# A change to a kernel

A Trainium2 kernel in raw Bass. Each change is traced through the code before it is run; then its result is given, and at the end why.

## The inputs

From the reference program:

~~~python
kernel_name = 'mk_dlrm_tower_d1_rec_r8_5dce54'
~~~

The reference program's inputs, by name, type and shape:

~~~text
dense_ctx: float32 [2048, 16]
ids: int32 [2048, 32]
tbl_0: float32 [1250, 256]
tbl_1: float32 [1000, 256]
tbl_2: float32 [1000, 256]
tbl_3: float32 [1000, 256]
tbl_4: float32 [12500, 256]
tbl_5: float32 [1250, 256]
tbl_6: float32 [1250, 256]
tbl_7: float32 [1000, 256]
tbl_8: float32 [12500, 256]
tbl_9: float32 [1000, 256]
tbl_10: float32 [1250, 256]
tbl_11: float32 [1000, 256]
tbl_12: float32 [12500, 256]
tbl_13: float32 [1000, 256]
tbl_14: float32 [1000, 256]
tbl_15: float32 [1000, 256]
tbl_16: float32 [12500, 256]
tbl_17: float32 [12500, 256]
tbl_18: float32 [1250, 256]
tbl_19: float32 [1000, 256]
tbl_20: float32 [1000, 256]
tbl_21: float32 [1000, 256]
tbl_22: float32 [12500, 256]
tbl_23: float32 [1250, 256]
tbl_24: float32 [1250, 256]
tbl_25: float32 [1000, 256]
tbl_26: float32 [1000, 256]
tbl_27: float32 [12500, 256]
tbl_28: float32 [1000, 256]
tbl_29: float32 [12500, 256]
tbl_30: float32 [1000, 256]
tbl_31: float32 [1000, 256]
W_top1: float32 [512, 512]
b_top1: float32 [512]
W_top2: float32 [512, 256]
b_top2: float32 [256]
W_top3: float32 [256, 1]
~~~

## The kernel

This version passes the check below. Lines that stand in the diff are not repeated here, as marked.

~~~python
import concourse.bass as bass
from concourse import mybir
from concourse.alu_op_type import AluOpType as ALU
from contextlib import ExitStack
F32 = mybir.dt.float32
F32R = mybir.dt.float32r
I32 = mybir.dt.int32
U32 = mybir.dt.uint32
ACT = mybir.ActivationFunctionType
P = 128
B = 2048
N = 32
D = 256
C = 16
H1 = 512
H2 = 256
PAIRS = N * (N - 1) // 2
FEAT = PAIRS + C
PAIR_AT = [r * (2 * N - r - 1) // 2 for r in range(N)]
KD = D // P
KF = FEAT // P
K1 = H1 // P
K2 = H2 // P
SELECTED = (26, 28, 30, 31)
NM = len(SELECTED)
NG = N - NM
ORDER = [f for f in range(N) if f not in SELECTED] + list(SELECTED)
VM = 1000
KV = -(-VM // P)
# ... lines 30 to 39 stand in the diff
GROUPS = B // GROUP
SPG = GROUP // STEP
BPG = GROUP // SPB
# ... lines 43 to 78 stand in the diff
    return plan
# ... lines 80 to 92 stand in the diff
            return stack.enter_context(nc.sbuf_tensor(name, shape, dt))
        def ps(name, cols=512):
            return stack.enter_context(nc.psum_tensor(name, [P, cols], F32))
        def sem(name):
            return stack.enter_context(nc.semaphore(name))
        ids_sb = sb("ids_sb", [P, STEPS * TILES], I32)
        base_sb = sb("base_sb", [P, TILES])
        ident_sb = sb("ident_sb", [P, P])
        chunk_row_sb = sb("chunk_row_sb", [P, KV])
        ids_m_sb = sb("ids_m_sb", [P, 2, NM, LOT], I32)
        ctx_sb = sb("ctx_sb", [P, GROUPS, SPB, C])
        w1_sb = sb("w1_sb", [P, KF, H1])
        b1_sb = sb("b1_sb", [P, K1])
        w2_sb = sb("w2_sb", [P, K1, H2])
        b2_sb = sb("b2_sb", [P, K2])
        w3_sb = sb("w3_sb", [P, K2])
        row_at = sb("row_at", [P, 2, TILES], U32)
        rows = sb("rows", [P, 2, TILES, D])
        rows_t = sb("rows_t", [P, 2, 2, KD, STEP * N], F32R)
        tab_hi = sb("tab_hi", [P, NM, KV, D], F32R)
        tab_lo = sb("tab_lo", [P, NM, KV, D], F32R)
        hot = sb("hot", [P, HOTS, LOT], F32R)
        sel_t = sb("sel_t", [P, 2, KD, NM, LOT])
        gram = sb("gram", [P, N, BPG])
        turned_m = sb("turned_m", [P, SPB, N, N])
# ... lines 118 to 127 stand in the diff
        four_ps = [gram_ps[i][:, j * 512:(j + 1) * 512] for i in range(2) for j in range(2)]
        dense_ps = ps("dense_ps")
        sel_ps = ps("sel_ps")[:, :].rearrange("p (k s) -> p k s", k=KD)
        ids_in, ids_rest_in, ident_in = sem("ids_in"), sem("ids_rest_in"), sem("ident_in")
        tab_in = [sem(f"tab_in{f}") for f in range(NM)]
        chunk_row_in, consts_in = sem("chunk_row_in"), sem("consts_in")
        ids_m_in = [sem(f"ids_m_in{i}") for i in range(2)]
        staged = sem("staged")
        slots_taken = sem("slots_taken")
        landed = [sem(f"landed{i}") for i in range(2 * BANKS)]
# ... lines 138 to 144 stand in the diff
        split_hi, split_lo = sem("split_hi"), sem("split_lo")
        hot_done = sem("hot_done")
        sel_done = sem("sel_done")
        sel_kept = sem("sel_kept")
        full = [sem(f"full{i}") for i in range(2)]
        done = [sem(f"done{i}") for i in range(2)]
        paired = sem("paired")
        stored = sem("stored")
        block = stack.enter_context(nc.Block())
# ... lines 154 to 174 stand in the diff
            sp.dma_start(w2_sb[:, :, :], w2.rearrange("(k p) n -> p k n", p=P)).then_inc(consts_in, 16)
# ... lines 176 to 207 stand in the diff
                if c == 0:
                    for k in range(KD):
                        pe.wait_ge(kept_lo[k], n + BANKS)
                if not isinstance(n, int) or n >= 2:
                    pe.wait_ge(gram_kept, n - 1)
                for b in range(BPU):
                    for k in range(KD):
                        at = (c * BPU + b) * P
                        last = nc.tensor.matmul(
                            gram_ps[c][:, b * 2 * P:(b + 1) * 2 * P].rearrange("p (h x) -> p h x", h=2),
                            rows_t[:, par, 0, k, at:at + P], rows_t[:, par, :, k, at:at + P],
                            start=(k == 0), stop=(k == KD - 1))
# ... lines 220 to 230 stand in the diff
                        rows_v = V_LAST if v == KV - 1 else P
                        for tab in (tab_hi, tab_lo):
                            last = nc.tensor.matmul(
                                sel_ps[:, k, :], tab[0:rows_v, f, v, k * P:(k + 1) * P],
                                hot[0:rows_v, c, :], start=(v == 0 and k == 0 and tab is tab_hi),
                                stop=(v == KV - 1 and k == KD - 1 and tab is tab_lo))
                last.then_inc(sel_done, 1)
# ... lines 238 to 259 stand in the diff
                        last = nc.tensor.transpose(bank[0:end, c * P:(c + 1) * P],
                                                   gram[:, j, 0:end], ident_sb[:, :])
                elif kind == "t2":
                    pe.wait_ge(paired, d * 8 + PAIRED[n])
                    k = KF - 1 - n
                    for c in range(SPB):
                        last = nc.tensor.transpose(bank[:, c * P:c * P + end],
# ... lines 267 to 290 stand in the diff
                    if not (isinstance(g, int) and g == GROUPS - 1 and i == SPG - 1):
# ... lines 292 to 313 stand in the diff
                group(g, plan_of(g))
            group(GROUPS - 1, plan_of(GROUPS - 1))
            for kind, n in late_plan():
# ... lines 317 to 340 stand in the diff
                    place, _, hi_lo = own_of(gram, gram_ps, c, s, first_block)
                    last = nc.vector.tensor_tensor(place, hi_lo, place, ALU.add)
                last.then_inc(gram_kept, 1)
            def build_hot(chunk, lot, par):
# ... lines 345 to 355 stand in the diff
                    for fill in range(max(0, n - 1), n + 1):
                        emptied(dve.wait_ge, done, d, fill)
                    for r in range(N - 4 * (n + 1), N - 4 * n):
                        if r < N - 1:
                            last = nc.vector.tensor_tensor(
                                feat[blocks, :, PAIR_AT[r]:PAIR_AT[r] + N - 1 - r],
# ... lines 362 to 392 stand in the diff
                        dense(kind, n, d, part, d if part is WHOLE else GROUPS - 1)
                    keep_gram(c, g * UPG + u, u * BPU)
# ... lines 395 to 424 stand in the diff
                group(g, plan_of(g))
            group(GROUPS - 1, plan_of(GROUPS - 1))
            for kind, n in late_plan():
# ... lines 428 to 441 stand in the diff
                    place, hi_hi, _ = own_of(gram, gram_ps, c, s, first_block)
# ... lines 443 to 460 stand in the diff
                    last = nc.scalar.copy(*features_of(feat_t, bank, n, blocks, cols))
                elif kind == "l1":
                    last = nc.scalar.activation(h1[:, n, 0:cols], bank[:, 0:cols], ACT.Relu,
                                                bias=b1_sb[:, n:n + 1])
                elif kind == "l2":
                    last = nc.scalar.activation(h2[:, n, 0:cols], bank[:, 0:cols], ACT.Relu,
                                                bias=b2_sb[:, n:n + 1])
                else:
                    if not isinstance(d, int) or d > 0:
                        act.wait_ge(stored, d * 16)
                    last = nc.scalar.copy(y_sb[0:1, 0:cols].rearrange("p (b s) -> p s b", s=SPB),
                                          bank[0:1, 0:cols].rearrange("p (s b) -> p s b", s=SPB))
                last.then_inc(done[1], 1)
                if kind == "l3":
                    emptied(act.wait_ge, done, d, fill)
                    act.dma_start(y[:, bass.ds(g * GROUP + part[0] * SPB, cols)],
                                  y_sb[:, 0:cols]).then_inc(stored, 16)
            def group(g, plan):
                for u in range(UPG):
# ... lines 480 to 486 stand in the diff
                    for kind, n, d, part in plan.get(u, ()):
# ... lines 488 to 511 stand in the diff
                group(g, plan_of(g))
            group(GROUPS - 1, plan_of(GROUPS - 1))
# ... lines 514 to 519 stand in the diff
    at = slice(s * N, (s + 1) * N)
# ... lines 521 to 532 stand in the diff
    j0 = N - 4 * (n + 1)
    return (turned_m[blocks, :, j0:j0 + 4, :],
            bank[blocks, :].rearrange("p (j s i) -> p s j i", j=4, s=SPB))
def features_of(feat_t, bank, n, blocks, cols):
    return (feat_t[:, KF - 1 - n, 0:cols].rearrange("p (s b) -> p s b", s=SPB),
            bank[:, :].rearrange("p (s b) -> p s b", s=SPB)[:, :, blocks])
def kernel(dense_ctx, ids, W_top1, b_top1, W_top2, b_top2, W_top3, **tables):
    import numpy as np
# ... lines 541 to 557 stand in the diff
        "w1": np.asarray(W_top1)[w1_rows],
        "b1": np.ascontiguousarray(np.asarray(b_top1).reshape(K1, P).T),
        "w2": np.asarray(W_top2),
        "b2": np.ascontiguousarray(np.asarray(b_top2).reshape(K2, P).T),
        "w3": np.ascontiguousarray(np.asarray(W_top3).reshape(K2, P).T),
    }
    nc = bacc.Bacc("TRN2", target_bir_lowering=False, num_devices=1)
    args = [nc.dram_tensor(n, a.shape, mybir.dt.from_np(a.dtype), kind="ExternalInput").ap()
            for n, a in arrays.items()]
    y = nc.dram_tensor("y", (1, B), F32, kind="ExternalOutput").ap()
    dlrm_tower(nc, *args, y)
    result = run_bass_kernel_spmd(nc, [arrays], core_ids=[0])
    return result.results[0]["y"].reshape(B, 1)
~~~

## The check

Each version is built for the chip and then run in the instruction-level simulator with its race detector on. The run must end, and the outputs must be finite and agree with the reference within bounds. A version can fail by a data race, a semaphore race, a deadlock, NaN or inf, wrong values, a read of memory that it has not written, or a refusal by the build. The simulator fills memory that was never written with NaN and refuses most reads of bytes that still belong to an earlier tile.

## Change 1, to the kernel above

~~~diff
--- before.py
+++ after.py
@@ -30,10 +30,11 @@
 V_LAST = VM - (KV - 1) * P
 STEP = 32
 FPG = P // STEP
-TILES = NG // FPG
+TILES = N // FPG
 STEPS = B // STEP
-BANK = [4, TILES - 4]
-BANKS = len(BANK)
+BANKS = 2
+TPB = TILES // BANKS
+BANK = [TPB, NG // FPG - TPB]
 SPB = P // N
 BPU = STEP // SPB // BANKS
 GROUP = 512
@@ -43,36 +44,42 @@
 UPG = SPG * BANKS
 LOT = 256
 LOTS = B // LOT
+SPL = LOT // STEP
+ALL_ROUNDS = SPL // 2
 UPL = UPG * LOT // GROUP
 HOTS = KV // 2
 PIECES = NM * 2
 WHOLE, EARLY, LATE = (0, BPG), (0, 96), (96, 32)
-FILL = {"t1": 0, "t2": 8, "l1": 12, "l2": 16, "l3": 19}
-FILLS = (9, 10)
+FILL = {"t1": 0, "t2": 8, "l1": 12, "l2": 16, "l3": 18}
+FILLS = (4, 15)
 INSIDE = 100
-DENSE_PLAN = ([("t1", n, INSIDE) for n in range(8)] + [("pair", n, n) for n in range(8)]
-              + [("t2", k, 8 + k) for k in range(4)] + [("l1", m, 12 + 2 * m) for m in range(4)]
-              + [("l2", 0, 20), ("l2", 1, 21), ("l3", 0, 23)])
-EARLY_PLAN = ([("t1", n, INSIDE + 24) for n in range(8)] + [("pair", n, 24 + n // 4) for n in range(8)]
-              + [("t2", k, 26 + k // 2) for k in range(4)]
-              + [("l1", m, 28 + m // 2) for m in range(4)]
-              + [("l2", 0, 30), ("l2", 1, 30), ("l3", 0, 31)])
-SELECT_AT = [1, 3, 5, 7, 9, 11, 13, 14]
+def run_plan(t1, pairs, t2, l1, l2, l3):
+    return ([("t1", n, INSIDE + t1) for n in range(8)] + [("pair", n, u) for n, u in enumerate(pairs)]
+            + [("t2", n, u) for n, u in enumerate(t2)]
+            + [("l1" + "ab"[h % 2], h // 2, u) for h, u in enumerate(l1)]
+            + [("l2" + "ab"[h % 2], h // 2, u) for h, u in enumerate(l2)] + [("l3", 0, l3)])
+DENSE_PLAN = run_plan(0, [0, 1, 1, 2, 2, 3, 3, 4], [4, 4, 6, 6], [8, 10, 12, 14, 16, 18, 20, 22],
+                      [24, 26, 28, 30], 31)
+FINAL_PLAN = run_plan(0, [0, 1, 1, 2, 2, 3, 3, 4], [4, 4, 6, 6], [8, 8, 10, 10, 12, 12, 14, 14],
+                      [16, 16, 17, 17], 19)
+EARLY_PLAN = run_plan(24, [24, 24, 24, 24, 24, 25, 25, 25], [25, 25, 26, 26],
+                      [27, 27, 28, 28, 29, 29, 30, 30], [30, 30, 31, 31], 31)
+SELECT_AT = [1, 3, 5, 7, 9, 11, 13, 15]
 PAIRED = [8 - max(r for r in range(N) if PAIR_AT[r] <= (KF - 1 - n) * P) // 4 for n in range(KF)]
 def plan_of(g):
     last = isinstance(g, int) and g == GROUPS - 1
     pieces = []
-    if not isinstance(g, int) or g > 0:
-        pieces += [(k, n, u, g - 1, WHOLE) for k, n, u in DENSE_PLAN]
+    if isinstance(g, int) and g == 0:
+        pieces += [("split", f, max(0, SELECT_AT[2 * f] - 3), 1, 0) for f in range(NM)]
+    else:
+        pieces += [(k, n, u, g - 1, WHOLE) for k, n, u in (FINAL_PLAN if last else DENSE_PLAN)]
     if last:
         pieces += [(k, n, u, g, EARLY) for k, n, u in EARLY_PLAN]
     for half in range(1 if last else 2):
         lot = g * 2 + half + 1
         for p, at in enumerate(SELECT_AT):
             pieces.append(("sel", p, half * UPL + at, lot, half))
-            for c in range(HOTS):
-                unit = SELECT_AT[p - 1] if p and c < HOTS // 2 else at - 1
-                pieces.append(("hot", p * HOTS + c, half * UPL + unit, lot, half))
+            pieces += [("hot", p * HOTS + c, half * UPL + at - 1, lot, half) for c in range(HOTS)]
     plan = {}
     for kind, n, unit, d, part in sorted(pieces, key=lambda x: x[0] == "hot"):
         plan.setdefault(unit, []).append((kind, n, d, part))
@@ -80,13 +87,17 @@
 def late_plan():
     steps = [(k, n) for n in range(8) for k in ("t1", "pair")]
     return steps + [(k, n) for k, n, _ in DENSE_PLAN if k not in ("t1", "pair")]
+def owner(fill):
+    return 0 if fill < FILL["t2"] and fill % 2 == 0 else 1
+def count_of(d, fill):
+    return d * FILLS[owner(fill)] + ((fill // 2 if fill < FILL["t2"] else fill - FILL["t2"] + 4) + 1)
 def units_until(d, part):
     if part is WHOLE:
         return d * UPG + UPG
     return (GROUPS - 1) * UPG + (part[0] + part[1]) // BPU
 def emptied(wait, done, d, fill):
-    wait(done[fill % 2], d * FILLS[fill % 2] + (fill // 2 + 1))
-def dlrm_tower(nc, table, ids, base, ident, tab_m, ids_m, chunk_row, ctx_rows, w1, b1, w2, b2, w3, y):
+    wait(done[owner(fill)], count_of(d, fill))
+def dlrm_tower(nc, table, ids, base, ident, ids_m, chunk_row, ctx_rows, w1, b1, w2, b2, w3, y):
     stack = ExitStack()
     with stack:
         def sb(name, shape, dt=F32):
@@ -118,10 +129,12 @@
         flat = turned_m[:, :, :, :].rearrange("p s j i -> p (s j i)")
         h1 = flat[:, 0:K1 * GROUP].rearrange("p (k n) -> p k n", k=K1)
         h2 = flat[:, K1 * GROUP:(K1 + K2) * GROUP].rearrange("p (k n) -> p k n", k=K2)
-        tab_raw = [t.rearrange("p (f c d) -> p f c d", f=2, c=KV)
-                   for t in (gram[:, :, :].rearrange("p a b -> p (a b)"), flat)]
         feat = sb("feat", [P, SPB, FEAT])
         feat_t = sb("feat_t", [P, KF, GROUP])
+        tab_raw = [flat[:, 0:KV * D], flat[:, KV * D:2 * KV * D],
+                   feat_t[:, :, :].rearrange("p k n -> p (k n)"),
+                   sel_t[:, 0, :, :, :].rearrange("p k f s -> p (k f s)")]
+        tab_raw = [t.rearrange("p (c d) -> p c d", c=KV) for t in tab_raw]
         y_sb = sb("y_sb", [1, GROUP])
         turn_ps = [ps(f"turn_ps{k}") for k in range(KD)]
         gram_ps = [ps(f"gram_ps{i}", 1024) for i in range(2)]
@@ -138,7 +151,6 @@
         turned = [sem(f"turned{k}") for k in range(KD)]
         kept_hi = [sem(f"kept_hi{k}") for k in range(KD)]
         kept_lo = [sem(f"kept_lo{k}") for k in range(KD)]
-        first_hi, first_lo = sem("first_hi"), sem("first_lo")
         multiplied = sem("multiplied")
         half_kept = sem("half_kept")
         gram_kept = sem("gram_kept")
@@ -154,21 +166,22 @@
         @block.sync
         def _(sp):
             early = 2 * TILES
-            def load_ids_m(lot, par):
+            def load_ids_m(lot, par=None):
+                par = lot % 2 if par is None else par
                 sp.dma_start(ids_m_sb[:, par, :, :],
                              ids_m[:, bass.ds(lot * LOT, LOT)].partition_broadcast(P)
                              ).then_inc(ids_m_in[par], 16)
             sp.dma_start(ids_sb[:, 0:early], ids[:, 0:early]).then_inc(ids_in, 16)
+            sp.dma_start(ids_sb[:, early:], ids[:, early:]).then_inc(ids_rest_in, 16)
+            load_ids_m(1)
             for f in range(NM):
-                sp.dma_start(tab_raw[f // 2][:, f % 2, 0:KV - 1, :],
-                             tab_m[f, 0:(KV - 1) * P, :].rearrange("(c p) d -> p c d", p=P)
+                first = table.shape[0] - (NM - f) * VM
+                sp.dma_start(tab_raw[f][:, 0:KV - 1, :],
+                             table[first:first + (KV - 1) * P, :].rearrange("(c p) d -> p c d", p=P)
                              ).then_inc(tab_in[f], 16)
-                sp.dma_start(tab_raw[f // 2][0:V_LAST, f % 2, KV - 1, :], tab_m[f, (KV - 1) * P:VM, :]
+                sp.dma_start(tab_raw[f][0:V_LAST, KV - 1, :], table[first + (KV - 1) * P:first + VM, :]
                              ).then_inc(tab_in[f], 16)
-                if f == 0:
-                    load_ids_m(0, 0)
-            load_ids_m(1, 1)
-            sp.dma_start(ids_sb[:, early:], ids[:, early:]).then_inc(ids_rest_in, 16)
+            load_ids_m(2)
             sp.dma_start(ctx_sb[:, :, :, :],
                          ctx_rows.rearrange("(g t) (s c) -> t g s c", t=BPG, c=C)).then_inc(consts_in, 16)
             sp.dma_start(w1_sb[:, :, :], w1.rearrange("(k p) n -> p k n", p=P)).then_inc(consts_in, 16)
@@ -176,32 +189,43 @@
             sp.dma_start(b1_sb[:, :], b1).then_inc(consts_in, 16)
             sp.dma_start(b2_sb[:, :], b2).then_inc(consts_in, 16)
             sp.dma_start(w3_sb[:, :], w3).then_inc(consts_in, 16)
-            with sp.Fori(1, GROUPS) as g:
-                for par in range(2):
-                    sp.wait_ge(hot_done, g * (2 * PIECES * HOTS) + (par - 1) * (PIECES * HOTS))
-                    load_ids_m(g * 2 + par, par)
+            with sp.Fori(1, GROUPS - 1) as g:
+                for lot in range(1, 3):
+                    sp.wait_ge(hot_done, g * (2 * PIECES * HOTS) + (lot - 2) * (PIECES * HOTS))
+                    load_ids_m(g * 2 + lot, lot % 2)
+            sp.wait_ge(hot_done, (LOTS - 3) * (PIECES * HOTS))
+            load_ids_m(LOTS - 1)
         @block.gpsimd
         def _(pool):
-            with pool.Fori(0, STEPS // 2) as r:
+            def gather(r, bank):
                 for par in range(2):
                     for c in range(BANKS):
                         pool.wait_ge(staged, r * (2 * BANKS) + (par * BANKS + c + 1))
                         pool.sem_inc(slots_taken, 1)
-                        for t in range(4 * c, 4 * c + BANK[c]):
+                        for t in range(TPB * c, TPB * c + bank[c]):
                             nc.gpsimd.indirect_dma_start(
                                 out=rows[:, par, t, :], out_offset=None, in_=table,
                                 in_offset=bass.IndirectOffsetOnAxis(ap=row_at[:, par, t:t + 1], axis=0),
                             ).then_inc(landed[par * BANKS + c], 16)
+            with pool.Fori(0, ALL_ROUNDS) as r:
+                gather(r, [TPB] * BANKS)
+            with pool.Fori(ALL_ROUNDS, STEPS // 2) as r:
+                gather(r, BANK)
         @block.tensor
         def _(pe):
             def turn(par, c, rnd, n):
-                pe.wait_ge(landed[par * BANKS + c], rnd * (16 * BANK[c]) + 16 * BANK[c])
+                tiles = bank_tiles(rnd, c)
+                if tiles == BANK[c]:
+                    pe.wait_ge(landed[par * BANKS + c],
+                               rnd * (16 * BANK[c]) + 16 * (BANK[c] + ALL_ROUNDS * (TPB - BANK[c])))
+                else:
+                    pe.wait_ge(landed[par * BANKS + c], (rnd + 1) * (16 * TPB))
                 for k in range(KD):
                     if not isinstance(n, int) or n > 0:
                         pe.wait_ge(kept_lo[k], n)
-                    for t in range(BANK[c]):
+                    for t in range(tiles):
                         last = nc.tensor.transpose(turn_ps[k][:, t * P:(t + 1) * P],
-                                                   rows[:, par, 4 * c + t, k * P:(k + 1) * P],
+                                                   rows[:, par, TPB * c + t, k * P:(k + 1) * P],
                                                    ident_sb[:, :])
                     last.then_inc(turned[k], 1)
             def multiply(par, c, n):
@@ -220,11 +244,11 @@
                 last.then_inc(multiplied, 1)
             def select(piece, lot):
                 f, half = divmod(piece, 2)
-                pe.wait_ge(hot_done, lot * (PIECES * HOTS) + (piece + 1) * HOTS)
-                if isinstance(lot, int) and lot == 0 and half == 0:
+                pe.wait_ge(hot_done, lot * (PIECES * HOTS) + (piece + 1 - PIECES) * HOTS)
+                if isinstance(lot, int) and lot == 1 and half == 0:
                     pe.wait_ge(split_lo, 2 * f + 2)
-                if half == 0 and (f or not isinstance(lot, int) or lot):
-                    pe.wait_ge(sel_kept, lot * NM + f)
+                if half == 0 and (f or not isinstance(lot, int) or lot > 1):
+                    pe.wait_ge(sel_kept, lot * NM + (f - NM))
                 for k in range(KD):
                     for c in range(HOTS):
                         v = half * HOTS + c
@@ -238,22 +262,20 @@
             def dense(kind, n, d, part):
                 if kind == "pair":
                     return
+                kind, half = kind[:2], kind[2:]
                 fill = FILL[kind] + n
                 bank = bank_for(four_ps, dense_ps, fill, part)
                 end = part[0] + part[1]
                 cols = SPB * part[1]
                 if kind == "t1" and n == 0:
                     pe.wait_ge(gram_kept, units_until(d, part))
-                if fill > FILL["t2"] and part is not LATE:
-                    emptied(pe.wait_ge, done, d, 17 if kind == "l3" else fill - 1)
-                elif fill >= 4 and (kind == "t1" or part is LATE):
-                    emptied(pe.wait_ge, done, d, fill - 4)
-                elif kind == "t2":
-                    for i in range(2):
-                        if not isinstance(d, int) or d > 0:
-                            pe.wait_ge(done[i], d * FILLS[i])
-                elif not isinstance(d, int) or d > 0:
-                    pe.wait_ge(done[fill % 2], d * FILLS[fill % 2])
+                if half != "b":
+                    if fill > FILL["t2"] and part is not LATE:
+                        emptied(pe.wait_ge, done, d, fill - 1)
+                    elif fill >= 4 and (kind == "t1" or part is LATE):
+                        emptied(pe.wait_ge, done, d, fill - 4)
+                    elif kind == "t2" and (not isinstance(d, int) or d > 0):
+                        pe.wait_ge(done[1], d * FILLS[1])
                 if kind == "t1":
                     for c in range(4):
                         j = N - 4 * (n + 1) + c
@@ -267,24 +289,24 @@
                                                    feat[0:end, c, k * P:(k + 1) * P],
                                                    ident_sb[0:end, 0:end])
                 elif kind == "l1":
-                    emptied(pe.wait_ge, done, d, 10)
-                    emptied(pe.wait_ge, done, d, 11)
-                    for k in range(KF):
+                    if half != "b":
+                        emptied(pe.wait_ge, done, d, FILL["l1"] - 1)
+                    for k in halves(KF, half):
                         last = nc.tensor.matmul(bank[:, 0:cols], w1_sb[:, k, n * P:(n + 1) * P],
                                                 feat_t[:, k, 0:cols], start=(k == 0), stop=(k == KF - 1))
                 elif kind == "l2":
-                    emptied(pe.wait_ge, done, d, 14)
-                    emptied(pe.wait_ge, done, d, 15)
-                    for k in range(K1):
+                    if half != "b":
+                        emptied(pe.wait_ge, done, d, FILL["l2"] - 1)
+                    for k in halves(K1, half):
                         last = nc.tensor.matmul(bank[:, 0:cols], w2_sb[:, k, n * P:(n + 1) * P],
                                                 h1[:, k, 0:cols], start=(k == 0), stop=(k == K1 - 1))
                 else:
-                    emptied(pe.wait_ge, done, d, 16)
-                    emptied(pe.wait_ge, done, d, 17)
+                    emptied(pe.wait_ge, done, d, FILL["l3"] - 1)
                     for k in range(K2):
                         last = nc.tensor.matmul(bank[0:1, 0:cols], w3_sb[:, k:k + 1],
                                                 h2[:, k, 0:cols], start=(k == 0), stop=(k == K2 - 1))
-                last.then_inc(full[fill % 2], 1)
+                if half != "a":
+                    last.then_inc(full[owner(fill)], 1)
             def group(g, plan):
                 for u in range(UPG):
                     i, c = divmod(u, BANKS)
@@ -292,22 +314,20 @@
                         turn((i + 1) % 2, c, g * (SPG // 2) + (i + 1) // 2, g * UPG + (u + BANKS))
                     for kind, n, d, part in plan.get(INSIDE + u, ()):
                         dense(kind, n, d, part)
-                        if n == 7:
-                            emptied(pe.wait_ge, done, d, 6)
-                            emptied(pe.wait_ge, done, d, 7)
+                    for before in range(2):
+                        if INSIDE + u - before in plan:
+                            _, _, d, _ = plan[INSIDE + u - before][0]
+                            for fill in range(4 + 2 * before, 6 + 2 * before):
+                                emptied(pe.wait_ge, done, d, fill)
                     multiply(i % 2, c, g * UPG + u)
                     for kind, n, d, part in plan.get(u, ()):
                         if kind == "sel":
                             select(n, d)
-                        elif kind != "hot":
+                        elif kind not in ("hot", "split"):
                             dense(kind, n, d, part)
             pe.wait_ge(ident_in, 16)
-            for p in range(PIECES):
-                if p == 2:
-                    for c in range(BANKS):
-                        turn(0, c, 0, c)
-                select(p, 0)
-            pe.wait_ge(first_lo, 1)
+            for c in range(BANKS):
+                turn(0, c, 0, c)
             group(0, plan_of(0))
             pe.wait_ge(consts_in, 16 * 6)
             with pe.Fori(1, GROUPS - 1) as g:
@@ -317,24 +337,24 @@
                 dense(kind, n, GROUPS, LATE)
         @block.vector
         def _(dve):
-            def keep_lo(par, c, k):
-                out, src = bank_of(rows_t, turn_ps, par, c, k, 1)
-                hi, _ = bank_of(rows_t, turn_ps, par, c, k, 0)
+            def keep_lo(par, c, k, tiles):
+                out, src = bank_of(rows_t, turn_ps, par, c, k, 1, tiles)
+                hi, _ = bank_of(rows_t, turn_ps, par, c, k, 0, tiles)
                 return nc.vector.tensor_tensor(out, src, hi.bitcast(F32), ALU.subtract)
             def keep_lo_selected(par, i):
                 out, src = selected_of(rows_t, sel_t, par, i, 1)
                 hi, _ = selected_of(rows_t, sel_t, par, i, 0)
                 return nc.vector.tensor_tensor(out, src, hi.bitcast(F32), ALU.subtract)
-            def keep_turned(par, c, n, i, selected=True):
+            def keep_turned(par, c, n, i, tiles):
                 for k in range(KD):
                     dve.wait_ge(kept_hi[k], n + 1)
-                    if k == KD - 1 and c == BANKS - 1 and selected:
+                    if k == KD - 1 and tiles < TPB:
                         keep_lo_selected(par, i)
-                    keep_lo(par, c, k).then_inc(kept_lo[k], 1)
+                    keep_lo(par, c, k, tiles).then_inc(kept_lo[k], 1)
             def stage(par, c, step):
-                nc.vector.tensor_tensor(row_at[:, par, 4 * c:4 * c + BANK[c]],
-                                        ids_sb[:, bass.ds(step * TILES + 4 * c, BANK[c])],
-                                        base_sb[:, 4 * c:4 * c + BANK[c]], ALU.add).then_inc(staged, 1)
+                nc.vector.tensor_tensor(row_at[:, par, TPB * c:TPB * (c + 1)],
+                                        ids_sb[:, bass.ds(step * TILES + TPB * c, TPB)],
+                                        base_sb[:, TPB * c:TPB * (c + 1)], ALU.add).then_inc(staged, 1)
             def keep_gram(c, n, first_block):
                 dve.wait_ge(half_kept, n + 1)
                 for s in range(SPB):
@@ -345,11 +365,17 @@
                 f, v = divmod(chunk, KV)
                 c = v % HOTS
                 if chunk == 0:
-                    dve.wait_ge(ids_m_in[par], (lot - par) * 8 + 16)
-                if c == 0 and (not isinstance(lot, int) or lot or chunk):
-                    dve.wait_ge(sel_done, lot * PIECES + chunk // HOTS)
+                    dve.wait_ge(ids_m_in[par], lot * 8 + par * 8)
+                if c == 0 and (not isinstance(lot, int) or lot > 1 or chunk):
+                    dve.wait_ge(sel_done, lot * PIECES + (chunk // HOTS - PIECES))
                 nc.vector.tensor_scalar(hot[:, c, :], ids_m_sb[:, par, f, :],
                                         chunk_row_sb[:, v:v + 1], None, ALU.is_equal).then_inc(hot_done, 1)
+            def split(f):
+                for v, (chunks, valid) in enumerate(((slice(0, KV - 1), P), (slice(KV - 1, KV), V_LAST))):
+                    dve.wait_ge(split_hi, 2 * f + v + 1)
+                    nc.vector.tensor_tensor(
+                        tab_lo[0:valid, f, chunks, :], tab_raw[f][0:valid, chunks, :],
+                        tab_hi[0:valid, f, chunks, :].bitcast(F32), ALU.subtract).then_inc(split_lo, 1)
             def dense(kind, n, d, part, g):
                 blocks = slice(part[0], part[0] + part[1])
                 if kind == "pair":
@@ -362,31 +388,21 @@
                                 turned_m[blocks, :, r, r + 1:N], turned_m[blocks, :, r + 1:N, r], ALU.add)
                     last.then_inc(paired, 1)
                     return
-                fill = FILL[kind] + n
-                if fill % 2:
+                fill = FILL[kind[:2]] + n
+                if owner(fill) != 0:
                     return
-                bank = bank_for(four_ps, dense_ps, fill, part)
-                cols = SPB * part[1]
-                dve.wait_ge(full[0], d * FILLS[0] + (fill // 2 + 1))
-                if kind == "t1":
-                    if n == 0:
-                        nc.vector.tensor_copy(feat[blocks, :, PAIRS:FEAT], ctx_sb[blocks, g, :, :])
-                    last = nc.vector.tensor_copy(*columns_of(turned_m, bank, n, blocks))
-                elif kind == "t2":
-                    last = nc.vector.tensor_copy(*features_of(feat_t, bank, n, blocks, cols))
-                elif kind == "l1":
-                    last = nc.vector.tensor_scalar(h1[:, n, 0:cols], bank[:, 0:cols],
-                                                   b1_sb[:, n:n + 1], 0.0, ALU.add, ALU.max)
-                else:
-                    last = nc.vector.tensor_scalar(h2[:, n, 0:cols], bank[:, 0:cols],
-                                                   b2_sb[:, n:n + 1], 0.0, ALU.add, ALU.max)
-                last.then_inc(done[0], 1)
+                dve.wait_ge(full[0], count_of(d, fill))
+                if n == 0:
+                    nc.vector.tensor_copy(feat[blocks, :, PAIRS:FEAT], ctx_sb[blocks, g, :, :])
+                nc.vector.tensor_copy(*columns_of(turned_m, bank_for(four_ps, dense_ps, fill, part), n,
+                                                  blocks)).then_inc(done[0], 1)
             def group(g, plan):
                 last_group = isinstance(g, int) and g == GROUPS - 1
                 for u in range(UPG):
                     i, c = divmod(u, BANKS)
                     if not (last_group and i == SPG - 1):
-                        keep_turned((i + 1) % 2, c, g * UPG + (u + BANKS), (i + 1) % SPG)
+                        keep_turned((i + 1) % 2, c, g * UPG + (u + BANKS), (i + 1) % SPG,
+                                    step_tiles(g, i + 1, c))
                     if not (last_group and i + 3 >= SPG):
                         stage((i + 1) % 2, c, g * SPG + (i + 3))
                     for kind, n, d, part in plan.get(INSIDE + u, ()):
@@ -395,30 +411,19 @@
                     for kind, n, d, part in plan.get(u, ()):
                         if kind == "hot":
                             build_hot(n, d, (part + 1) % 2)
+                        elif kind == "split":
+                            split(n)
                         elif kind != "sel":
                             dense(kind, n, d, part, d if part is WHOLE else GROUPS - 1)
             dve.wait_ge(ids_in, 32)
             for par in range(2):
                 nc.vector.tensor_tensor(row_at[:, par, :], ids_sb[:, par * TILES:(par + 1) * TILES],
                                         base_sb[:, :], ALU.add).then_inc(staged, BANKS)
+            dve.wait_ge(ids_rest_in, 16)
+            for c in range(BANKS):
+                keep_turned(0, c, c, 0, TPB)
+                stage(0, c, 2)
             dve.wait_ge(chunk_row_in, 16)
-            for p in range(PIECES):
-                f, half = divmod(p, 2)
-                if p == 3:
-                    dve.wait_ge(ids_rest_in, 16)
-                    for c in range(BANKS):
-                        keep_turned(0, c, c, 0, selected=False)
-                        stage(0, c, 2)
-                if half == 0:
-                    for v, (chunks, valid) in enumerate(((slice(0, KV - 1), P), (slice(KV - 1, KV), V_LAST))):
-                        dve.wait_ge(split_hi, 2 * f + v + 1)
-                        nc.vector.tensor_tensor(
-                            tab_lo[0:valid, f, chunks, :], tab_raw[f // 2][0:valid, f % 2, chunks, :],
-                            tab_hi[0:valid, f, chunks, :].bitcast(F32), ALU.subtract).then_inc(split_lo, 1)
-                for c in range(HOTS):
-                    build_hot(p * HOTS + c, 0, 0)
-            dve.wait_ge(first_hi, 1)
-            keep_lo_selected(0, 0).then_inc(first_lo, 1)
             dve.wait_ge(consts_in, 16 * 6)
             group(0, plan_of(0))
             with dve.Fori(1, GROUPS - 1) as g:
@@ -428,14 +433,14 @@
                 dense(kind, n, GROUPS, LATE, GROUPS - 1)
         @block.scalar
         def _(act):
-            def keep_turned(par, c, n, i, lots=None):
+            def keep_turned(par, c, n, i, tiles, lot=None):
                 for k in range(KD):
                     act.wait_ge(turned[k], n + 1)
-                    if k == KD - 1 and c == BANKS - 1 and lots is not None:
-                        if i % (SPG // 2) == 0:
-                            act.wait_ge(sel_kept, lots * NM)
+                    if k == KD - 1 and tiles < TPB:
+                        if i % SPL == 0:
+                            act.wait_ge(sel_kept, lot * NM)
                         nc.scalar.copy(*selected_of(rows_t, sel_t, par, i, 0))
-                    nc.scalar.copy(*bank_of(rows_t, turn_ps, par, c, k, 0)).then_inc(kept_hi[k], 1)
+                    nc.scalar.copy(*bank_of(rows_t, turn_ps, par, c, k, 0, tiles)).then_inc(kept_hi[k], 1)
             def keep_half(c, n, first_block):
                 act.wait_ge(multiplied, n + 1)
                 for s in range(SPB):
@@ -443,18 +448,24 @@
                     last = nc.scalar.activation(place, hi_hi, ACT.Copy, scale=0.5)
                 last.then_inc(half_kept, 1)
             def keep_selected(f, lot, par):
-                act.wait_ge(sel_done, lot * PIECES + 2 * (f + 1))
+                act.wait_ge(sel_done, lot * PIECES + (2 * (f + 1) - PIECES))
                 for k in range(KD):
                     last = nc.scalar.copy(sel_t[:, par, k, f, :], sel_ps[:, k, :])
                 last.then_inc(sel_kept, 1)
+            def split(f):
+                act.wait_ge(tab_in[f], 32)
+                for chunks, valid in ((slice(0, KV - 1), P), (slice(KV - 1, KV), V_LAST)):
+                    nc.scalar.copy(tab_hi[0:valid, f, chunks, :], tab_raw[f][0:valid, chunks, :]
+                                   ).then_inc(split_hi, 1)
             def dense(kind, n, d, part, g):
+                kind, half = kind[:2], kind[2:]
                 fill = FILL.get(kind, 0) + n
-                if kind == "pair" or fill % 2 == 0:
+                if kind == "pa" or half == "a" or owner(fill) != 1:
                     return
                 bank = bank_for(four_ps, dense_ps, fill, part)
                 cols = SPB * part[1]
                 blocks = slice(part[0], part[0] + part[1])
-                act.wait_ge(full[1], d * FILLS[1] + (fill // 2 + 1))
+                act.wait_ge(full[1], count_of(d, fill))
                 if kind == "t1":
                     last = nc.scalar.copy(*columns_of(turned_m, bank, n, blocks))
                 elif kind == "t2":
@@ -480,7 +491,7 @@
                     i, c = divmod(u, BANKS)
                     if not (isinstance(g, int) and g == GROUPS - 1 and i == SPG - 1):
                         keep_turned((i + 1) % 2, c, g * UPG + (u + BANKS), (i + 1) % SPG,
-                                    g * 2 + ((i + 1) * 2 // SPG + 1))
+                                    step_tiles(g, i + 1, c), g * 2 + (i + 1) // SPL)
                     for kind, n, d, part in plan.get(INSIDE + u, ()):
                         dense(kind, n, d, part, d if part is WHOLE else GROUPS - 1)
                     keep_half(c, g * UPG + u, u * BPU)
@@ -488,24 +499,15 @@
                         if kind == "sel":
                             if n % 2:
                                 keep_selected(n // 2, d, (part + 1) % 2)
+                        elif kind == "split":
+                            split(n)
                         elif kind != "hot":
                             dense(kind, n, d, part, d if part is WHOLE else GROUPS - 1)
             act.dma_start(base_sb[:, :], base).then_inc(ids_in, 16)
             act.dma_start(ident_sb[:, :], ident).then_inc(ident_in, 16)
             act.dma_start(chunk_row_sb[:, :], chunk_row).then_inc(chunk_row_in, 16)
-            for f in range(NM):
-                act.wait_ge(tab_in[f], 32)
-                for chunks, valid in ((slice(0, KV - 1), P), (slice(KV - 1, KV), V_LAST)):
-                    nc.scalar.copy(tab_hi[0:valid, f, chunks, :], tab_raw[f // 2][0:valid, f % 2, chunks, :]
-                                   ).then_inc(split_hi, 1)
-                if f == 1:
-                    keep_selected(0, 0, 0)
-                    for c in range(BANKS):
-                        keep_turned(0, c, c, 0)
-            for f in range(1, NM):
-                keep_selected(f, 0, 0)
-            act.wait_ge(sel_kept, NM)
-            nc.scalar.copy(*selected_of(rows_t, sel_t, 0, 0, 0)).then_inc(first_hi, 1)
+            for c in range(BANKS):
+                keep_turned(0, c, c, 0, TPB)
             act.wait_ge(consts_in, 16 * 6)
             group(0, plan_of(0))
             with act.Fori(1, GROUPS - 1) as g:
@@ -514,6 +516,12 @@
             for kind, n in late_plan():
                 dense(kind, n, GROUPS, LATE, GROUPS - 1)
             act.wait_ge(stored, 16 * (GROUPS + 1))
+def halves(count, half):
+    return {"": range(count), "a": range(count // 2), "b": range(count // 2, count)}[half]
+def bank_tiles(rnd, c):
+    return TPB if isinstance(rnd, int) and rnd < ALL_ROUNDS else BANK[c]
+def step_tiles(g, i, c):
+    return bank_tiles(i // 2 if isinstance(g, int) and g == 0 else ALL_ROUNDS, c)
 def bank_for(four_ps, dense_ps, fill, part):
     return four_ps[fill % 4] if fill < FILL["t2"] or part is LATE else dense_ps
 def own_of(gram, gram_ps, c, s, first_block):
@@ -521,12 +529,12 @@
     own = gram_ps[c][at, :].rearrange("p (b h x) -> p b h x", b=BPU, h=2)
     return (gram[at, :, first_block:first_block + BPU].rearrange("p j b -> p b j"),
             own[:, :, 0, at], own[:, :, 1, at])
-def bank_of(rows_t, turn_ps, par, c, k, lo):
-    f0 = sum(BANK[:c]) * FPG
-    return (rows_t[:, par, lo, k, :].rearrange("p (s f) -> p f s", f=N)[:, f0:f0 + BANK[c] * FPG, :],
-            turn_ps[k][:, 0:BANK[c] * P].rearrange("p (f s) -> p f s", s=STEP))
+def bank_of(rows_t, turn_ps, par, c, k, lo, tiles):
+    f0 = c * TPB * FPG
+    return (rows_t[:, par, lo, k, :].rearrange("p (s f) -> p f s", f=N)[:, f0:f0 + tiles * FPG, :],
+            turn_ps[k][:, 0:tiles * P].rearrange("p (f s) -> p f s", s=STEP))
 def selected_of(rows_t, sel_t, par, i, lo):
-    lot, step = divmod(i, SPG // 2)
+    lot, step = divmod(i, SPL)
     return (rows_t[:, par, lo, :, :].rearrange("p k (s f) -> p k f s", f=N)[:, :, NG:N, :],
             sel_t[:, lot, :, :, step * STEP:(step + 1) * STEP])
 def columns_of(turned_m, bank, n, blocks):
@@ -541,17 +549,16 @@
     import concourse.bacc as bacc
     from concourse.bass_utils import run_bass_kernel_spmd
     parts = [np.asarray(tables[f"tbl_{f}"]) for f in ORDER]
-    first = np.cumsum([0] + [t.shape[0] for t in parts[:NG - 1]])
+    first = np.cumsum([0] + [t.shape[0] for t in parts[:N - 1]])
     ids = np.asarray(ids)[:, ORDER]
     pairs = [sorted((ORDER[i], ORDER[j])) for i in range(N) for j in range(i + 1, N)]
     w1_rows = [PAIR_AT[i] + j - i - 1 for i, j in pairs] + list(range(PAIRS, FEAT))
     arrays = {
-        "table": np.concatenate(parts[:NG], axis=0),
-        "ids": np.ascontiguousarray(ids[:, :NG].reshape(STEPS, STEP, TILES, FPG)
+        "table": np.concatenate(parts, axis=0),
+        "ids": np.ascontiguousarray(ids.reshape(STEPS, STEP, TILES, FPG)
                                     .transpose(3, 1, 0, 2).reshape(P, STEPS * TILES)),
         "base": np.repeat(first.reshape(TILES, FPG).T, STEP, axis=0).astype(np.float32),
         "ident": np.eye(P, dtype=np.float32),
-        "tab_m": np.stack(parts[NG:]),
         "ids_m": np.ascontiguousarray(ids[:, NG:].T),
         "chunk_row": (np.arange(KV)[None, :] * P + np.arange(P)[:, None]).astype(np.float32),
         "ctx_rows": np.asarray(dense_ctx).reshape(B // SPB, SPB * C),
~~~

### Trace

1. The hunks in order.
- Constants: TILES 7 to 8, `TPB`=4, `BANK`=[4,3], SPL=8, ALL_ROUNDS=4, new FILL/FILLS, new plans, `SELECT_AT` ending in 15 instead of 14, new "split" pieces in group 0.
- `owner`/`count_of` replace the parity arithmetic on `done`/`full`.
- `tab_raw` aliases flat, feat_t and sel_t[:,0].
- `first_hi`, `first_lo` are dropped.
- SP: ids_m loads begin at lot 1; the tables are read from `table`.
- Pool: `gather` in two loops.
- PE: `turn`, `select`, dense halves, no opening selects.
- DVE and ACT: `tiles` argument, `split`, fill ownership, counts shifted by one lot, preludes removed.
- Helpers and host arrays: eight tiles per step, one table.

2. Constants. N=32, NG=28, STEP=32, FPG=4, SPB=4, BPU=4, SPG=16, UPG=32, GROUPS=4, LOTS=8, KV=8, HOTS=4, PIECES=8, UPL=16. Space: tab_hi, tab_lo, rows_t at 32768 each give 98304. rows, sel_t, gram, turned_m at 16384 give 163840. feat, feat_t, w1, ids_m at 8192 give 196608. hot and w2 give 204800. ids_sb and y_sb give 208896. ctx 1024, ident 512 and about 160 of small tensors give 210592. The Trainium skill's SBUF page puts usable space near 208 KiB (212992), so the sum fits with about 2.3 KiB spare.

3. Do the `landed` counts match the gathers? Bank 0 always takes `rnd * 64 + 64`, four DMAs of 16 per round. Bank 1 in rounds 0 to 3 waits `(rnd + 1) * 64`. In round 4 it waits 4*48 + 16*(3+4) = 304, and the gathers give 4*64+48 = 304. Register rounds use the same formula. These agree.

4. Do staging and row reuse hold? `stage` writes four columns of row_at per bank, and TILES=8 fits `step * TILES + TPB * c`. The DVE reaches `stage` after `keep_turned`, which follows `kept_hi`, `turned` and `landed`, so the old gathers are complete. Prelude: two increments of BANKS, then `stage(0, c, 2)` after `ids_rest_in`. Closed.

5. Do the `tab_raw` aliases collide? flat holds 4096 elements, two tables of 2048. feat_t is 4*512=2048, and sel_t[:,0] is 2*4*256=2048. First rewrites: flat and feat_t by group 1 dense work, behind `gram_kept` of group 0. sel_t[:,0] is rewritten by lot 2 (half 1, par 0) from unit 19. Lot 1 writes par 1. PE passes `split_lo` 8 before lot 1's f=3, so the DVE reads of `tab_raw[3]` are done before any lot 2 `sel_done`. Closed.

6. ids_m. `load_ids_m(1)` goes to par 1 and `load_ids_m(2)` to par 0. `build_hot` waits lot*8+par*8: lot 1 gives 16, lot 2 gives 16, lot 3 gives 32. The reloads of lots 3 and 4 wait for hot_done 32 and 64, and lot 7 waits for 160 = five lots. These agree.

7. `count_of`: DVE owns fills 0,2,4,6, four per round. ACT owns fills 1,3,5,7 (counts 1 to 4), t2 (5 to 8), l1 (9 to 12), l2 (13,14), l3 (15). FILLS=(4,15) agrees.

8. Selection counts. `select` waits hot_done (lot-1)*32+(p+1)*4. `build_hot` waits sel_done (lot-1)*8+p. `keep_selected` waits (lot-1)*8+2(f+1). All are consistent with lot 1 being first. Group 0, unit 0: ACT splits table 0, DVE splits then builds four hots (the sort puts hot last), and PE selects piece 0 at unit 1. The first trips move.

9. When does ACT need the whole of lot 1? Its `keep_turned` has `if k == KD - 1 and tiles < TPB:` then `if i % SPL == 0: act.wait_ge(sel_kept, lot * NM)`. In group 0 at u=15, i=7 and c=1. The call passes (i+1)%16 = 8, `step_tiles(0, 8, 1)` = bank_tiles(4, 1) = 3 < 4, and lot = 0*2 + 8//8 = 1. Since 8 % 8 == 0, ACT waits for sel_kept >= 4.

10. Who provides the fourth increment? Only `keep_selected` increments `sel_kept`, and ACT runs it for odd pieces: `if n % 2: keep_selected(n // 2, ...)`. Pieces 1, 3, 5, 7 lie at `half * UPL + at`, half 0: units 3, 7, 11 and 15. The fourth is in plan[15].

11. Does plan[15] come before or after `keep_turned` inside unit 15? The ACT loop in order: `keep_turned(...)`, `plan.get(INSIDE + u, ())`, `keep_half(...)`, then `for kind, n, d, part in plan.get(u, ()):` holding "sel". So at the wait sel_kept is 3, and the fourth increment lies later in ACT's own stream. Under the former list the last entry was 14, which put `keep_selected(3)` in unit 14, one unit before this wait.

12. Can another engine raise it? `sel_kept` has no other incrementer: PE only waits on it in `select`, and SP and DVE do not touch it. Lot 0 is no longer selected, so no earlier surplus exists; the `lot * NM` count itself excludes lot 0. ACT's stream runs in program order, so the wait cannot pass.

13. What do the others do? PE at unit 15 issues `turn`, then `multiply(1, 1, 15)`, then `select(7, 1)`. Even if `sel_done` reaches 8, ACT does not reach `keep_selected(3)`. DVE stops in `keep_turned` on `kept_hi[1]`, because ACT's copy after the wait is the one that increments it. No engine can release ACT.

14. Could something fail before unit 15 of group 0? PSUM is two turn banks, four gram, one dense, one sel: eight. The four-tile turn uses 512 columns, one full bank. Step 0 to 7 rows of rows_t are all written, since bank 1 with four tiles covers features 16 to 31. The hot buffer is rewritten only after `sel_done`. Operands of the splits are SBUF with matching partitions. Nothing earlier is found.

15. Weighing: the hang at group 0, unit 15 is met on every schedule and precedes all dense work, so the later plans do not matter. The forecast is that ACT waits for an increment that stands after the wait in its own queue, and the run stops.

Verdict before the run: it deadlocks (chance of passing: 3 in 100).

### Result

The version deadlocked.

~~~text
DeadlockException: Deadlock detected!
simulate(): machine quiescent with 37 timeline(s) still parked — deadlock:
  core 0 I-202: parked on SemWait { wait: SyncWait { sync_type: semaphore, id: 111, ant_name: Some("staged"), wait_mode: sem_ge_reg, wait_value: None, wait_reg: Some("Pool_tmp_199") }, receive_overhead_ns: 8 }
  core 0 I-3806: parked on SemWait { wait: SyncWait { sync_type: semaphore, id: 120, ant_name: Some("kept_hi1"), wait_mode: sem_ge_imm, wait_value: Some(18), wait_reg: None }, receive_overhead_ns: 7 }
  core 0 I-5572: parked on SemWait { wait: SyncWait { sync_type: semaphore, id: 130, ant_name: Some("sel_kept"), wait_mode: sem_ge_imm, wait_value: Some(4), wait_reg: None }, receive_overhead_ns: 8 }
[cut]
~~~

## Trying a fix

Steps 9 to 13 already found this fault. The parked `sel_kept` wait for 4 is ACT's at unit 15 of group 0, ahead of its own fourth increment. `kept_hi1` at 18 is the DVE wait with n = 17 in that unit, and Pool's `staged` wait follows.

~~~diff
--- before.py
+++ after.py
@@ -65,5 +65,5 @@
 EARLY_PLAN = run_plan(24, [24, 24, 24, 24, 24, 25, 25, 25], [25, 25, 26, 26],
                       [27, 27, 28, 28, 29, 29, 30, 30], [30, 30, 31, 31], 31)
-SELECT_AT = [1, 3, 5, 7, 9, 11, 13, 15]
+SELECT_AT = [1, 3, 5, 7, 9, 11, 13, 14]
 PAIRED = [8 - max(r for r in range(N) if PAIR_AT[r] <= (KF - 1 - n) * P) // 4 for n in range(KF)]
 def plan_of(g):
~~~

`keep_selected(3)` moves to units 14 and 30, ahead of the waits at 15 and 31. Its four hots move to units 13 and 29, where DVE waits for piece 6, selected by PE in that same unit. PE needs only hots from unit 12 and earlier work of the other engines, so no cycle forms. Split units, counts and space stay the same. The main risk is a race or fault in later groups that the early stop hid. Chance of passing: 82 in 100.

The patched version passed the check.

The run confirms that the order is cured in the simulator; the patched version was not run on a chip. The patch cures the fault by taking back one entry of the change and leaves the rest standing. It gives up the even spacing: piece 6's selection and the building of piece 7's four hots now share units 13 and 29. The same edit mends unit 31 and the same units of the later groups, which no run tested alone, and the printed lines show no other place to mend.

## Why change 1 failed

The rule, from the code and the parked wait, is that an engine cannot pass a wait whose missing increment follows it in its own stream. Before the change, the last entry of `SELECT_AT` was 14, so the fourth `keep_selected` of a lot stood one unit ahead of the wait for that lot. A chip would hang too: the Trainium skill's page on debugging hangs names unsatisfiable semaphore waits as a cause.

The trace in hindsight. The forecast before the first run was right. Steps 9 to 11 decided it and hold, and step 13 foresaw where DVE would park. The patched version changes only the last `SELECT_AT` entry, so its pass shows that nothing in the rest of the change fails the check in the simulator. The trace did not mention the second instance at u=31 of group 0, where lot 2 needs 8, nor those of later groups, where the same order would have been met.

To carry over. When a schedule table moves a piece of work, check every wait that needs that piece's increment. If wait and increment are in one engine's stream and nothing else can supply the count, the increment must stand first, and inside one unit the order of the unit's body decides. If they are on different engines, check that the waits form no cycle.
